# A decoder layer: state-space scan, quantised linear layers, mixture of experts

A Trainium2 kernel in Tile, and a series of changes to it. Each change is traced through the code, then its result is given.

The kernel runs three phases over four batches of 512 tokens. `phase_scan` normalises and projects each batch, then for each of eight channel chunks runs a gated selective scan over sixteen states with `tensor_tensor_scan`, sums the states in PSUM through identity matmuls, and after the chunks stores their output projection plus the residual to `x1` in DRAM. `phase_quant` reloads it into `xres` and applies two smoothed, 8-bit-rounded linear layers whose integers are multiplied in bf16. `phase_moe` computes top-two routing weights and accumulates sixteen routed and four shared expert slices in four PSUM banks. No semaphore is written by hand: dependencies between tile accesses and the slot counts (`bufs`) of each tag order the engines and DMAs.

## The inputs

The reference program's inputs, by name, type and shape:

~~~text
x: float32 [4, 512, 512]
fside_BxS2xS2_0: float32 [4, 512, 512]
ctx_1024: float32 [4, 512, 256]
L0_attn_in_proj_weight: float32 [2048, 512]
L0_attn_conv1d_weight: float32 [1024, 1, 4]
L0_attn_x_proj_weight: float32 [160, 1024]
L0_attn_dt_proj_weight: float32 [1024, 128]
L0_attn_dt_proj_bias: float32 [1024]
L0_attn_A_log: float32 [1024, 16]
L0_attn_D: float32 [1024]
L0_attn_out_proj_weight: float32 [512, 1024]
L0_ffn_gate_w: float32 [16, 512]
L0_ffn_w1: float32 [16, 128, 512]
L0_ffn_w2: float32 [16, 512, 128]
L0_ffn_w3: float32 [16, 128, 512]
L0_ffn_ws_gate: float32 [512, 512]
L0_ffn_ws_up: float32 [512, 512]
L0_ffn_ws_down: float32 [512, 512]
L0_ffn_shared_gate_w: float32 [1, 512]
~~~

## The kernel

This version passes the check below.

~~~python
from contextlib import ExitStack
import concourse.bass as bass
import concourse.tile as tile
from concourse import mybir
from concourse.masks import make_identity
from concourse._compat import with_exitstack
F32 = mybir.dt.float32
BF16 = mybir.dt.bfloat16
U32 = mybir.dt.uint32
AF = mybir.ActivationFunctionType
ALU = mybir.AluOpType
AX = mybir.AxisListType
PSUM = bass.MemoryType.PSUM
DRAM = bass.MemoryType.DRAM
P = 128
B = 4
L = 512
DM = 512
NT = L // P
NK = DM // P
DI = 1024
NC = DI // P
DS = 16
DTR = 128
DC = 4
NG = 2
I2 = 256
E = 16
NE = 20
EPS_LN = 1e-5
EPS_Q = 1e-6
QMAX = 127.0
MAGIC = 12582912.0
class Kernel:
    def __init__(self, ctx, tc, args):
        self.tc, self.nc = tc, tc.nc
        for name, ap in args.items():
            setattr(self, name, ap)
        nc = self.nc
        self.const = ctx.enter_context(tc.tile_pool(name="const", bufs=1))
        self.dram = ctx.enter_context(tc.tile_pool(name="dram", bufs=1, space=DRAM))
        self.small = ctx.enter_context(tc.tile_pool(name="small", bufs=2))
        self.ident = self.const.tile([P, P], F32, name="ident")
        make_identity(nc, self.ident)
        self.identb = self.const.tile([P, P], BF16, name="identb")
        nc.vector.tensor_copy(self.identb, self.ident)
        self.half = self.const.tile([P, 4], F32, name="half")
        nc.gpsimd.memset(self.half, 0.5)
        self.mhalf = self.const.tile([P, 4], F32, name="mhalf")
        nc.gpsimd.memset(self.mhalf, -0.5)
    def layernorm(self, out, x):
        nc, small = self.nc, self.small
        stats = small.tile([P, NT, 6], F32, name="ln_stats")
        mv = small.tile([P, NT, 2], F32, name="ln_mv")
        rstd = small.tile([P, NT], F32, name="ln_rstd")
        for t in range(NT):
            nc.vector.bn_stats(stats[:, t, :], x[:, t, :])
            nc.vector.bn_aggr(mv[:, t, :], stats[:, t, :])
        nc.vector.tensor_scalar_add(rstd, mv[:, :, 1], EPS_LN)
        nc.gpsimd.tensor_tensor(rstd, rstd, self.mhalf, ALU.pow)
        for t in range(NT):
            nc.vector.tensor_scalar(
                out[:, t, :], x[:, t, :], mv[:, t, 0:1], rstd[:, t : t + 1], ALU.subtract, ALU.mult
            )
    def bcast_row(self, ps, cols):
        for j, col in enumerate(cols):
            self.nc.tensor.matmul(
                ps[:, j * P : (j + 1) * P], col.to_broadcast([P, P]), self.ident, start=True, stop=True
            )
    def phase_scan(self):
        nc, tc = self.nc, self.tc
        with ExitStack() as ctx:
            w = ctx.enter_context(tc.tile_pool(name="w1", bufs=1))
            sb = ctx.enter_context(tc.tile_pool(name="sb1", bufs=2))
            self.sb = sb
            self.ps = ctx.enter_context(tc.tile_pool(name="ps1", bufs=2, space=PSUM))
            self.convw_sb = w.tile([P, NC, DC], F32, name="convw_sb")
            nc.sync.dma_start(self.convw_sb, self.convw)
            self.bdt_sb = w.tile([P, NC], F32, name="bdt_sb")
            nc.sync.dma_start(self.bdt_sb, self.bdt)
            self.dskip_sb = w.tile([P, NC], F32, name="dskip_sb")
            nc.sync.dma_start(self.dskip_sb, self.dskip)
            self.a_sb = w.tile([P, NC, DS], F32, name="a_sb")
            nc.sync.dma_start(self.a_sb, self.alog)
            state = self.scan_front(0)
            self.scan_gate(state)
            self.wx_sb = w.tile([P, NC, DTR + 2 * DS], F32, name="wx_sb")
            nc.sync.dma_start(self.wx_sb, self.wx)
            self.wdt_sb = w.tile([P, DI], F32, name="wdt_sb")
            nc.sync.dma_start(self.wdt_sb, self.wdt)
            self.wout_sb = w.tile([P, NC, DM], F32, name="wout_sb")
            nc.sync.dma_start(self.wout_sb, self.wout)
            nc.scalar.activation(self.a_sb, self.a_sb, AF.Exp)
            nc.vector.tensor_scalar_mul(self.a_sb, self.a_sb, -1.0)
            self.scan_project(state)
            for g in range(DS // NG):
                self.scan_bcast(state, g)
            for b in range(B):
                after = None
                for c in range(NC):
                    if c == NC - 2 and b + 1 < B:
                        after = self.scan_front(b + 1)
                    if c == NC - 1 and after:
                        self.scan_gate(after)
                        self.scan_project(after)
                    self.scan_chunk(state, c, after if c == NC - 1 else None)
                self.scan_back(state)
                state = after
    def scan_front(self, b):
        nc, sb = self.nc, self.sb
        xin = sb.tile([P, NT, DM], F32, name="xin", bufs=1)
        nc.sync.dma_start(xin, self.x[b].rearrange("(t p) d -> p t d", p=P))
        self.layernorm(xin, xin)
        xnT = sb.tile([P, NK, L], F32, name="xnT", bufs=1)
        for k in range(NK):
            tp = self.ps.tile([P, L], F32, name="tp", tag="mm", bufs=4)
            for t in range(NT):
                nc.tensor.transpose(tp[:, t * P : (t + 1) * P], xin[:, t, k * P : (k + 1) * P], self.ident)
            nc.scalar.copy(xnT[:, k, :], tp)
        us = []
        for c in range(NC):
            pj = self.in_proj(xnT, c)
            u = sb.tile([P, L], F32, name="u", bufs=16)
            cw = self.convw_sb
            nc.scalar.activation(u, pj, AF.Copy, scale=cw[:, c, DC - 1 : DC])
            for j in range(1, DC):
                nc.vector.scalar_tensor_tensor(
                    u[:, j:], pj[:, : L - j], cw[:, c, DC - 1 - j : DC - j], u[:, j:], ALU.mult, ALU.add
                )
            nc.scalar.activation(u, u, AF.Silu)
            us.append(u)
        return {"b": b, "xnT": xnT, "u": us, "bc": {}}
    def in_proj(self, xnT, c):
        nc = self.nc
        win = self.sb.tile([P, NK, P], F32, name="win", bufs=3)
        nc.sync.dma_start(win, self.win[c])
        pj = self.ps.tile([P, L], F32, name="pj", tag="mm", bufs=4)
        for k in range(NK):
            nc.tensor.matmul(pj, win[:, k, :], xnT[:, k, :], start=(k == 0), stop=(k == NK - 1))
        return pj
    def scan_gate(self, st):
        st["gz"] = []
        for c in range(NC):
            pj = self.in_proj(st["xnT"], NC + c)
            gz = self.sb.tile([P, L], F32, name="gz", bufs=9)
            self.nc.scalar.activation(gz, pj, AF.Silu)
            st["gz"].append(gz)
    def scan_project(self, st):
        nc, sb = self.nc, self.sb
        pdt = self.ps.tile([P, L], F32, name="pdt", tag="mm", bufs=4)
        for c in range(NC):
            nc.tensor.matmul(pdt, self.wx_sb[:, c, 0:DTR], st["u"][c], start=(c == 0), stop=(c == NC - 1))
        dt = sb.tile([P, L], F32, name="dt", bufs=1)
        nc.scalar.copy(dt, pdt)
        pbc = self.ps.tile([P, L], F32, name="pbc", tag="mm", bufs=4)
        for c in range(NC):
            nc.tensor.matmul(
                pbc[: 2 * DS], self.wx_sb[:, c, DTR:], st["u"][c], start=(c == 0), stop=(c == NC - 1)
            )
        rows = sb.tile([2 * DS, L], F32, name="rows", bufs=1)
        nc.scalar.copy(rows, pbc[: 2 * DS])
        st["dt"], st["rows"] = dt, rows
    def scan_bcast(self, st, g):
        nc = self.nc
        bc = self.sb.tile([P, 2, NG, L], F32, name="bc", bufs=DS // NG)
        for s in range(2):
            for j in range(NG):
                r = s * DS + g * NG + j
                pb = self.ps.tile([P, L], F32, name="pb", tag="mm", bufs=4)
                nc.tensor.matmul(
                    pb, self.ident[: 2 * DS, r : r + 1].to_broadcast([2 * DS, P]), st["rows"], start=True, stop=True
                )
                nc.scalar.copy(bc[:, s, j, :], pb)
        st["bc"][g] = bc
    def scan_chunk(self, st, c, after):
        nc, sb = self.nc, self.sb
        u = st["u"][c]
        pd = self.ps.tile([P, L], F32, name="pd", tag="mm", bufs=4)
        nc.tensor.matmul(pd, self.wdt_sb[:, c * P : (c + 1) * P], st["dt"], start=True, stop=True)
        bias = self.bdt_sb[:, c : c + 1]
        e = sb.tile([P, L], F32, name="sp_e")
        w = sb.tile([P, L], F32, name="sp_w")
        delta = sb.tile([P, L], F32, name="delta")
        nc.scalar.activation(e, pd, AF.Abs, bias=bias)
        nc.scalar.activation(delta, pd, AF.Relu, bias=bias)
        nc.scalar.activation(e, e, AF.Exp, scale=-1.0)
        nc.vector.tensor_scalar_add(w, e, 1.0)
        nc.vector.scalar_tensor_tensor(e, w, -1.0, e, ALU.add, ALU.subtract)
        nc.scalar.activation(w, w, AF.Ln)
        nc.vector.tensor_sub(e, delta, e)
        nc.vector.tensor_add(delta, e, w)
        du = sb.tile([P, L], F32, name="du")
        nc.vector.tensor_mul(du, delta, u)
        py = self.ps.tile([P, L], F32, name="py", bufs=2)
        for g in range(DS // NG):
            bc = st["bc"][g]
            da = sb.tile([P, NG, L], F32, name="da")
            nc.gpsimd.memset(da[:, :, 0:1], 0.0)
            for j in range(NG):
                n = g * NG + j
                nc.scalar.activation(da[:, j, 1:], delta[:, 1:], AF.Exp, scale=self.a_sb[:, c, n : n + 1])
            h = sb.tile([P, NG, L], F32, name="h", bufs=3)
            nc.vector.tensor_mul(h, bc[:, 0], du.unsqueeze(1).to_broadcast([P, NG, L]))
            hf = h.rearrange("p j l -> p (j l)")
            nc.vector.tensor_tensor_scan(hf, da.rearrange("p j l -> p (j l)"), hf, 0.0, ALU.mult, ALU.add)
            nc.vector.tensor_mul(h, h, bc[:, 1])
            for j in range(NG):
                n = g * NG + j
                nc.tensor.matmul(py, self.ident, h[:, j, :], start=(n == 0), stop=(n == DS - 1))
            if after is not None:
                self.scan_bcast(after, g)
        nc.vector.scalar_tensor_tensor(u, u, self.dskip_sb[:, c : c + 1], py, ALU.mult, ALU.add)
        nc.vector.tensor_mul(u, u, st["gz"][c])
    def scan_back(self, st):
        nc, sb, b = self.nc, self.sb, st["b"]
        for t in range(NT):
            xr = sb.tile([P, DM], F32, name="xr", tag="sp_w")
            nc.sync.dma_start(xr, self.x[b, t * P : (t + 1) * P, :])
            po = self.ps.tile([P, DM], F32, name="po", bufs=2)
            for c in range(NC):
                nc.tensor.matmul(
                    po, st["u"][c][:, t * P : (t + 1) * P], self.wout_sb[:, c, :], start=(c == 0), stop=(c == NC - 1)
                )
            nc.vector.tensor_add(xr, xr, po)
            nc.sync.dma_start(self.x1[b * NT + t], xr)
    def phase_quant(self):
        nc, tc = self.nc, self.tc
        with ExitStack() as ctx:
            self.sb = sb = ctx.enter_context(tc.tile_pool(name="sb2", bufs=2))
            self.ps = ctx.enter_context(tc.tile_pool(name="ps2", bufs=2, space=PSUM))
            for b in range(B):
                x = self.xres[:, b * NT : (b + 1) * NT, :]
                for t in range(NT):
                    nc.sync.dma_start(x[:, t, :], self.x1[b * NT + t])
                fw = sb.tile([P, 4, DM], F32, name="fw")
                nc.sync.dma_start(fw, self.fside[b].rearrange("(o p) d -> p o d", p=P))
                fwT = sb.tile([P, NK, DM], F32, name="fwT")
                nc.sync.dma_start(fwT, self.fsideT[b].rearrange("(k p) o -> p k o", p=P))
                cw = sb.tile([P, 4, I2], F32, name="cw")
                nc.sync.dma_start(cw, self.ctxw[b].rearrange("(o p) i -> p o i", p=P))
                cwT = sb.tile([P, I2 // P, DM], F32, name="cwT")
                nc.sync.dma_start(cwT, self.ctxwT[b].rearrange("(k p) o -> p k o", p=P))
                xn = sb.tile([P, NT, DM], F32, name="xn")
                self.layernorm(xn, x)
                a = sb.tile([P, NT, I2], F32, name="a")
                def gated(t, ph, xsc, wsc):
                    h = sb.tile([P, DM], F32, name="hq")
                    nc.vector.scalar_tensor_tensor(h, ph, xsc, wsc, ALU.mult, ALU.mult)
                    g = sb.tile([P, I2], F32, name="gq")
                    nc.scalar.activation(g, h[:, :I2], AF.Silu)
                    nc.vector.tensor_mul(a[:, t, :], g, h[:, I2:])
                def added(t, ph, xsc, wsc):
                    h = sb.tile([P, DM], F32, name="hq")
                    nc.vector.scalar_tensor_tensor(h, ph, xsc, wsc, ALU.mult, ALU.mult)
                    nc.vector.tensor_add(x[:, t, :], x[:, t, :], h)
                self.quant_linear(xn, fw, fwT, DM, gated)
                self.quant_linear(a, cw, cwT, I2, added)
    def quant_linear(self, x, w, wT, width, take):
        nc, sb, small = self.nc, self.sb, self.small
        nk = width // P
        amx = small.tile([P, NK], F32, name="amx")[:, :nk]
        for k in range(nk):
            tp = self.ps.tile([P, L], F32, name="tp", tag="mm", bufs=2)
            for t in range(NT):
                nc.tensor.transpose(tp[:, t * P : (t + 1) * P], x[:, t, k * P : (k + 1) * P], self.ident)
            nc.vector.tensor_reduce(amx[:, k : k + 1], tp, AX.X, ALU.max, apply_absolute_value=True)
        amw = small.tile([P, NK], F32, name="amw")[:, :nk]
        nc.vector.tensor_reduce(amw, wT, AX.X, ALU.max, apply_absolute_value=True)
        s = small.tile([P, NK], F32, name="s")[:, :nk]
        rs = small.tile([P, NK], F32, name="rs")[:, :nk]
        nc.vector.tensor_scalar_max(amx, amx, EPS_Q)
        nc.vector.tensor_scalar_max(amw, amw, EPS_Q)
        nc.vector.reciprocal(amw, amw)
        nc.vector.tensor_mul(s, amx, amw)
        nc.gpsimd.tensor_tensor(s, s, self.half[:, :nk], ALU.pow)
        nc.vector.tensor_scalar_max(s, s, EPS_Q)
        nc.vector.reciprocal(rs, s)
        def row(cols, name):
            ps = self.ps.tile([P, L], F32, name="ps_" + name, tag="mm", bufs=2)
            self.bcast_row(ps, cols)
            out = sb.tile([P, L], F32, name=name, bufs=1)
            nc.scalar.copy(out[:, : len(cols) * P], ps[:, : len(cols) * P])
            return out[:, : len(cols) * P]
        s_row = row([s[:, k : k + 1] for k in range(nk)], "s_row")
        rs_row = row([rs[:, k : k + 1] for k in range(nk)], "rs_row")
        def scales(v, by, name):
            nc.vector.tensor_mul(v, v, by.unsqueeze(1).to_broadcast([P, NT, width]))
            sc = small.tile([P, NT], F32, name=name)
            nc.vector.tensor_reduce(sc, v, AX.X, ALU.max, apply_absolute_value=True)
            nc.vector.tensor_scalar(sc, sc, EPS_Q, 1.0 / QMAX, ALU.max, ALU.mult)
            rsc = small.tile([P, NT], F32, name="r" + name)
            nc.vector.reciprocal(rsc, sc)
            return sc, rsc
        def rounded(v, out):
            nc.vector.tensor_scalar(v, v, -QMAX, MAGIC, ALU.max, ALU.add)
            nc.scalar.activation(out, v, AF.Copy, bias=-MAGIC)
        wsc, rwsc = scales(w, s_row, "wsc")
        wsc_row = row([wsc[:, o : o + 1] for o in range(4)], "wsc_row")
        rwsc_row = row([rwsc[:, o : o + 1] for o in range(4)], "rwsc_row")
        for k in range(nk):
            nc.vector.scalar_tensor_tensor(wT[:, k, :], wT[:, k, :], s[:, k : k + 1], rwsc_row, ALU.mult, ALU.mult)
        nc.vector.tensor_scalar_min(wT, wT, QMAX)
        wqT = sb.tile([P, NK, DM], BF16, name="wqT")[:, :nk, :]
        rounded(wT, wqT)
        xsc, rxsc = scales(x, rs_row, "xsc")
        for t in range(NT):
            nc.vector.tensor_scalar(x[:, t, :], x[:, t, :], rxsc[:, t : t + 1], QMAX, ALU.mult, ALU.min)
        xq = sb.tile([P, NT, DM], BF16, name="xq")[:, :, :width]
        rounded(x, xq)
        xqT = sb.tile([P, NK, L], BF16, name="xqT")[:, :nk, :]
        for k in range(nk):
            tb = self.ps.tile([P, L], BF16, name="tb", bufs=2)
            for t in range(NT):
                nc.tensor.transpose(tb[:, t * P : (t + 1) * P], xq[:, t, k * P : (k + 1) * P], self.identb)
            nc.scalar.copy(xqT[:, k, :], tb)
        for t in range(NT):
            ph = self.ps.tile([P, DM], F32, name="ph", bufs=4)
            for k in range(nk):
                nc.tensor.matmul(
                    ph, xqT[:, k, t * P : (t + 1) * P], wqT[:, k, :], start=(k == 0), stop=(k == nk - 1)
                )
            take(t, ph, xsc[:, t : t + 1], wsc_row)
    def phase_moe(self):
        nc, tc = self.nc, self.tc
        with ExitStack() as ctx:
            wp = ctx.enter_context(tc.tile_pool(name="w3", bufs=1))
            self.sb = sb = ctx.enter_context(tc.tile_pool(name="sb3", bufs=2))
            self.ps = ps = ctx.enter_context(tc.tile_pool(name="ps3", bufs=1, space=PSUM))
            gate = wp.tile([P, NK, E + 1], F32, name="gate")
            nc.sync.dma_start(gate, self.gatew)
            iota = wp.tile([P, E], F32, name="iota")
            nc.gpsimd.iota(
                iota, pattern=[[1, E]], base=0, channel_multiplier=0, allow_small_or_imprecise_dtypes=True
            )
            w13, w2 = [], []
            for e in range(NE):
                a = wp.tile([P, 2, NK, P], F32, name=f"w13_{e}")
                nc.sync.dma_start(a, self.w13[e])
                c = wp.tile([P, DM], F32, name=f"w2_{e}")
                nc.sync.dma_start(c, self.w2[e])
                w13.append(a)
                w2.append(c)
            for b in range(B):
                x = self.xres[:, b * NT : (b + 1) * NT, :]
                xn = sb.tile([P, NT, DM], F32, name="xn3", bufs=1)
                self.layernorm(xn, x)
                xnT = sb.tile([P, NK, L], F32, name="xnT3")
                for k in range(NK):
                    tp = ps.tile([P, L], F32, name="tp", tag="g", bufs=2)
                    for t in range(NT):
                        nc.tensor.transpose(tp[:, t * P : (t + 1) * P], xn[:, t, k * P : (k + 1) * P], self.ident)
                    nc.vector.tensor_copy(xnT[:, k, :], tp)
                comb = self.route(xnT, gate, iota)
                acc = [ps.tile([P, DM], F32, name=f"acc{t}") for t in range(NT)]
                for e in range(NE):
                    pg = ps.tile([P, L], F32, name="pg", tag="g", bufs=2)
                    pu = ps.tile([P, L], F32, name="pu")
                    for i, pp in enumerate((pg, pu)):
                        for k in range(NK):
                            nc.tensor.matmul(
                                pp, w13[e][:, i, k, :], xnT[:, k, :], start=(k == 0), stop=(k == NK - 1)
                            )
                    pc = ps.tile([P, L], F32, name="pc")
                    ec = min(e, E)
                    self.bcast_row(pc, [comb[:, t, ec : ec + 1] for t in range(NT)])
                    g = sb.tile([P, L], F32, name="g")
                    nc.scalar.activation(g, pg, AF.Silu)
                    hm = sb.tile([P, L], F32, name="hm", bufs=3)
                    nc.vector.tensor_mul(g, g, pu)
                    nc.vector.tensor_mul(hm, g, pc)
                    for t in range(NT):
                        nc.tensor.matmul(
                            acc[t], hm[:, t * P : (t + 1) * P], w2[e], start=(e == 0), stop=(e == NE - 1)
                        )
                for t in range(NT):
                    o = sb.tile([P, DM], F32, name="o")
                    nc.vector.tensor_add(o, x[:, t, :], acc[t])
                    nc.sync.dma_start(self.out[b, t * P : (t + 1) * P, :], o)
    def route(self, xnT, gate, iota):
        nc, sb = self.nc, self.small
        pl = self.ps.tile([P, L], F32, name="pl", tag="g", bufs=2)
        for t in range(NT):
            for k in range(NK):
                nc.tensor.matmul(
                    pl[:, t * P : t * P + E + 1],
                    xnT[:, k, t * P : (t + 1) * P],
                    gate[:, k, :],
                    start=(k == 0),
                    stop=(k == NK - 1),
                )
        lg = sb.tile([P, NT, E + 1], F32, name="lg")
        nc.vector.tensor_copy(lg, pl.rearrange("p (t c) -> p t c", c=P)[:, :, : E + 1])
        comb = sb.tile([P, NT, E + 1], F32, name="comb")
        sg = sb.tile([P, NT], F32, name="sg")
        nc.scalar.activation(sg, lg[:, :, E], AF.Exp, scale=-1.0)
        nc.vector.tensor_scalar_add(sg, sg, 1.0)
        nc.vector.reciprocal(comb[:, :, E], sg)
        m = sb.tile([P, NT], F32, name="rt_m")
        nc.vector.tensor_reduce(m, lg[:, :, :E], AX.X, ALU.max, negate=True)
        p = sb.tile([P, NT, E], F32, name="rt_p")
        nc.vector.tensor_add(p, lg[:, :, :E], m.unsqueeze(2).to_broadcast([P, NT, E]))
        nc.scalar.activation(p, p, AF.Exp)
        nc.vector.tensor_reduce(m, p, AX.X, ALU.add)
        nc.vector.reciprocal(m, m)
        nc.vector.tensor_mul(p, p, m.unsqueeze(2).to_broadcast([P, NT, E]))
        top = sb.tile([P, NT, 8], F32, name="rt_top")
        idx = sb.tile([P, NT, 8], U32, name="rt_idx")
        idf = sb.tile([P, NT, 2], F32, name="rt_idf")
        for t in range(NT):
            nc.vector.max(top[:, t, :], p[:, t, :])
            nc.vector.max_index(idx[:, t, :], top[:, t, :], p[:, t, :])
        nc.vector.tensor_copy(idf, idx[:, :, 0:2])
        nc.vector.tensor_add(m, top[:, :, 0], top[:, :, 1])
        nc.vector.reciprocal(m, m)
        nc.vector.tensor_mul(top[:, :, 0:2], top[:, :, 0:2], m.unsqueeze(2).to_broadcast([P, NT, 2]))
        for t in range(NT):
            for i in range(2):
                to = comb[:, t, :E] if i == 0 else p[:, t, :]
                nc.vector.tensor_scalar(
                    to, iota, idf[:, t, i : i + 1], top[:, t, i : i + 1], ALU.is_equal, ALU.mult
                )
        nc.vector.tensor_add(comb[:, :, :E], comb[:, :, :E], p)
        return comb
    def run(self, ctx):
        self.x1 = self.dram.tile([B * NT, P, DM], F32, name="x1")
        self.phase_scan()
        res = ctx.enter_context(self.tc.tile_pool(name="res", bufs=1))
        self.xres = res.tile([P, B * NT, DM], F32, name="xres")
        self.phase_quant()
        self.phase_moe()
@with_exitstack
def decoder_layer(ctx: ExitStack, tc: tile.TileContext, args):
    Kernel(ctx, tc, args).run(ctx)
def _laid_out(i):
    import numpy as np
    ins = {}
    ins["x"] = i["x"]
    ins["win"] = i["L0_attn_in_proj_weight"].reshape(2 * NC, P, NK, P).transpose(0, 3, 2, 1)
    ins["convw"] = i["L0_attn_conv1d_weight"].reshape(NC, P, DC).transpose(1, 0, 2)
    ins["wx"] = i["L0_attn_x_proj_weight"].reshape(DTR + 2 * DS, NC, P).transpose(2, 1, 0)
    ins["wdt"] = i["L0_attn_dt_proj_weight"].T
    ins["bdt"] = i["L0_attn_dt_proj_bias"].reshape(NC, P).T
    ins["alog"] = i["L0_attn_A_log"].reshape(NC, P, DS).transpose(1, 0, 2)
    ins["dskip"] = i["L0_attn_D"].reshape(NC, P).T
    ins["wout"] = i["L0_attn_out_proj_weight"].reshape(DM, NC, P).transpose(2, 1, 0)
    ins["fside"] = i["fside_BxS2xS2_0"]
    ins["fsideT"] = i["fside_BxS2xS2_0"].transpose(0, 2, 1)
    ins["ctxw"] = i["ctx_1024"]
    ins["ctxwT"] = i["ctx_1024"].transpose(0, 2, 1)
    gate = np.concatenate([i["L0_ffn_gate_w"], i["L0_ffn_shared_gate_w"]])
    ins["gatew"] = gate.reshape(E + 1, NK, P).transpose(2, 1, 0)
    w1 = np.concatenate([i["L0_ffn_w1"], i["L0_ffn_ws_gate"].reshape(NE - E, P, DM)])
    w3 = np.concatenate([i["L0_ffn_w3"], i["L0_ffn_ws_up"].reshape(NE - E, P, DM)])
    ins["w13"] = np.stack([w1, w3], 1).reshape(NE, 2, P, NK, P).transpose(0, 4, 1, 3, 2)
    down = i["L0_ffn_ws_down"].T.reshape(NE - E, P, DM)
    ins["w2"] = np.concatenate([i["L0_ffn_w2"].transpose(0, 2, 1), down])
    return {name: np.ascontiguousarray(a) for name, a in ins.items()}
def kernel(**inputs):
    import numpy as np
    import concourse.bacc as bacc
    from concourse.bass_utils import run_bass_kernel_spmd
    ins = _laid_out({name: np.asarray(a) for name, a in inputs.items()})
    nc = bacc.Bacc("TRN2", target_bir_lowering=False, num_devices=1)
    args = {
        name: nc.dram_tensor(f"in_{name}", a.shape, mybir.dt.from_np(a.dtype), kind="ExternalInput").ap()
        for name, a in ins.items()
    }
    args["out"] = nc.dram_tensor("out_0", (B, L, DM), F32, kind="ExternalOutput").ap()
    with tile.TileContext(nc) as tc:
        decoder_layer(tc, args)
    r = run_bass_kernel_spmd(nc, [{f"in_{name}": a for name, a in ins.items()}], core_ids=[0])
    return r.results[0]["out_0"]
~~~

## The check

Each version is built for the chip and then run in the instruction-level simulator with its race detector on. The run must end, and the outputs must be finite and agree with the reference within bounds. A version can fail by a data race (a PSUM bank conflict among them), a semaphore race, a deadlock, NaN or inf, wrong values, a read of memory that it has not written, or a refusal by the build. The simulator fills memory that was never written with NaN and refuses most reads of bytes that still belong to an earlier tile. Tile gives a tile its slot at its first write; tiles of one tag take their slots in the order in which the code first writes them, while other ready work may be reordered; a deadlock over slots is found when the kernel is built.

## Change 1, to the kernel above

~~~diff
--- before.py
+++ after.py
@@ -83,7 +83,6 @@
             self.a_sb = w.tile([P, NC, DS], F32, name="a_sb")
             nc.sync.dma_start(self.a_sb, self.alog)
             state = self.scan_front(0)
-            self.scan_gate(state)
             self.wx_sb = w.tile([P, NC, DTR + 2 * DS], F32, name="wx_sb")
             nc.sync.dma_start(self.wx_sb, self.wx)
             self.wdt_sb = w.tile([P, DI], F32, name="wdt_sb")
@@ -101,7 +100,6 @@
                     if c == NC - 2 and b + 1 < B:
                         after = self.scan_front(b + 1)
                     if c == NC - 1 and after:
-                        self.scan_gate(after)
                         self.scan_project(after)
                     self.scan_chunk(state, c, after if c == NC - 1 else None)
                 self.scan_back(state)
@@ -117,34 +115,28 @@
             for t in range(NT):
                 nc.tensor.transpose(tp[:, t * P : (t + 1) * P], xin[:, t, k * P : (k + 1) * P], self.ident)
             nc.scalar.copy(xnT[:, k, :], tp)
-        us = []
-        for c in range(NC):
-            pj = self.in_proj(xnT, c)
-            u = sb.tile([P, L], F32, name="u", bufs=16)
-            cw = self.convw_sb
-            nc.scalar.activation(u, pj, AF.Copy, scale=cw[:, c, DC - 1 : DC])
-            for j in range(1, DC):
-                nc.vector.scalar_tensor_tensor(
-                    u[:, j:], pj[:, : L - j], cw[:, c, DC - 1 - j : DC - j], u[:, j:], ALU.mult, ALU.add
-                )
-            nc.scalar.activation(u, u, AF.Silu)
-            us.append(u)
-        return {"b": b, "xnT": xnT, "u": us, "bc": {}}
-    def in_proj(self, xnT, c):
-        nc = self.nc
-        win = self.sb.tile([P, NK, P], F32, name="win", bufs=3)
-        nc.sync.dma_start(win, self.win[c])
-        pj = self.ps.tile([P, L], F32, name="pj", tag="mm", bufs=4)
-        for k in range(NK):
-            nc.tensor.matmul(pj, win[:, k, :], xnT[:, k, :], start=(k == 0), stop=(k == NK - 1))
-        return pj
-    def scan_gate(self, st):
-        st["gz"] = []
-        for c in range(NC):
-            pj = self.in_proj(st["xnT"], NC + c)
-            gz = self.sb.tile([P, L], F32, name="gz", bufs=9)
-            self.nc.scalar.activation(gz, pj, AF.Silu)
-            st["gz"].append(gz)
+        accs, us, gzs = [], [], []
+        for c in range(2 * NC):
+            win = sb.tile([P, NK, P], F32, name="win", bufs=4)
+            nc.sync.dma_start(win, self.win[c])
+            pj = self.ps.tile([P, L], F32, name="pj", tag="mm", bufs=4)
+            for k in range(NK):
+                nc.tensor.matmul(pj, win[:, k, :], xnT[:, k, :], start=(k == 0), stop=(k == NK - 1))
+            if c < NC:
+                u = sb.tile([P, L], F32, name="u", bufs=11)
+                cw = self.convw_sb
+                nc.scalar.activation(u, pj, AF.Copy, scale=cw[:, c, DC - 1 : DC])
+                for j in range(1, DC):
+                    nc.vector.scalar_tensor_tensor(
+                        u[:, j:], pj[:, : L - j], cw[:, c, DC - 1 - j : DC - j], u[:, j:], ALU.mult, ALU.add
+                    )
+                nc.scalar.activation(u, u, AF.Silu)
+                us.append(u)
+            else:
+                gz = sb.tile([P, L], F32, name="gz", bufs=9)
+                nc.scalar.activation(gz, pj, AF.Silu)
+                gzs.append(gz)
+        return {"b": b, "u": us, "gz": gzs, "bc": {}}
     def scan_project(self, st):
         nc, sb = self.nc, self.sb
         pdt = self.ps.tile([P, L], F32, name="pdt", tag="mm", bufs=4)
@@ -180,15 +172,16 @@
         bias = self.bdt_sb[:, c : c + 1]
         e = sb.tile([P, L], F32, name="sp_e")
         w = sb.tile([P, L], F32, name="sp_w")
+        r = sb.tile([P, L], F32, name="sp_r", bufs=1)
         delta = sb.tile([P, L], F32, name="delta")
         nc.scalar.activation(e, pd, AF.Abs, bias=bias)
         nc.scalar.activation(delta, pd, AF.Relu, bias=bias)
         nc.scalar.activation(e, e, AF.Exp, scale=-1.0)
         nc.vector.tensor_scalar_add(w, e, 1.0)
-        nc.vector.scalar_tensor_tensor(e, w, -1.0, e, ALU.add, ALU.subtract)
+        nc.vector.scalar_tensor_tensor(r, w, -1.0, e, ALU.add, ALU.subtract)
         nc.scalar.activation(w, w, AF.Ln)
-        nc.vector.tensor_sub(e, delta, e)
-        nc.vector.tensor_add(delta, e, w)
+        nc.vector.tensor_sub(r, delta, r)
+        nc.vector.tensor_add(delta, r, w)
         du = sb.tile([P, L], F32, name="du")
         nc.vector.tensor_mul(du, delta, u)
         py = self.ps.tile([P, L], F32, name="py", bufs=2)
@@ -214,7 +207,7 @@
     def scan_back(self, st):
         nc, sb, b = self.nc, self.sb, st["b"]
         for t in range(NT):
-            xr = sb.tile([P, DM], F32, name="xr", tag="sp_w")
+            xr = sb.tile([P, DM], F32, name="xr")
             nc.sync.dma_start(xr, self.x[b, t * P : (t + 1) * P, :])
             po = self.ps.tile([P, DM], F32, name="po", bufs=2)
             for c in range(NC):
~~~

The change merges `scan_gate` and `in_proj` into `scan_front`, sets `u` to 11 slots and `win` to 4, adds `sp_r`, and gives `xr` its own tag. Two things are to be checked: whether every `u` of the next batch can get a slot before `scan_back` releases the current ones, and whether nine `gz` slots suffice with the gates written before chunk `NC - 2`.

`u` has 11 slots. Batch 0 holds 8 of them until `scan_back`, after chunk 7, has read every `st["u"][c]` for all four `t`. `scan_front(b + 1)` stands before chunk 6. Its first three `u` tiles take the remaining slots, and the fourth, for c = 3, waits.

The `AF.Copy` activation that first writes `u` is also a reader of `pj`. So the `pj` tiles of c = 3, 4, 5 and 6 get their matmuls and then hold all four `mm` slots. `pj` of c = 7 waits, and `pd` of chunk 6 comes later under the same tag. Without `pd`, chunks 6 and 7 never finish `u[6]` and `u[7]` of batch 0. Two `po` tiles hold both `po` slots for those terms, t = 2 and 3 never start, and no old `u` is released. The circle is closed.

Nine `gz` slots are no obstacle: chunks 0 to 5 return their gates, 9 − 2 = 7 new ones fit, and the eighth would hold one `mm` slot while chunk 6 uses another. The build ends in a deadlock over `u` and `mm`.

Verdict: it deadlocks.

Result: the version deadlocked.

~~~text
DeadlockException: Deadlock detected!
Tile xr_1610 (needed by I-1611, InstDMACopy from kernel.py::211) is waiting for a slot of tag 'xr' (without tag= or offset=, a tile's tag is its name) of pool 'sb1' (bufs=2); all of that tag's slots are held by xr_1584, xr_1597.
Tile xin_3420 (needed by I-3421, InstDMACopy from kernel.py::110) is waiting for a slot of tag 'xin' (without tag= or offset=, a tile's tag is its name) of pool 'sb1' (bufs=1); all of that tag's slots are held by xin_2230.
Tile po_1612 (needed by I-1613, InstMatmult from kernel.py::214) is waiting for a slot of tag 'po' (without tag= or offset=, a tile's tag is its name) of pool 'ps1' (bufs=2); all of that tag's slots are held by po_1586, po_1599.
[cut]
~~~

## Change 2, to the kernel above

~~~diff
--- before.py
+++ after.py
@@ -83,7 +83,6 @@
             self.a_sb = w.tile([P, NC, DS], F32, name="a_sb")
             nc.sync.dma_start(self.a_sb, self.alog)
             state = self.scan_front(0)
-            self.scan_gate(state)
             self.wx_sb = w.tile([P, NC, DTR + 2 * DS], F32, name="wx_sb")
             nc.sync.dma_start(self.wx_sb, self.wx)
             self.wdt_sb = w.tile([P, DI], F32, name="wdt_sb")
@@ -101,7 +100,6 @@
                     if c == NC - 2 and b + 1 < B:
                         after = self.scan_front(b + 1)
                     if c == NC - 1 and after:
-                        self.scan_gate(after)
                         self.scan_project(after)
                     self.scan_chunk(state, c, after if c == NC - 1 else None)
                 self.scan_back(state)
@@ -117,34 +115,28 @@
             for t in range(NT):
                 nc.tensor.transpose(tp[:, t * P : (t + 1) * P], xin[:, t, k * P : (k + 1) * P], self.ident)
             nc.scalar.copy(xnT[:, k, :], tp)
-        us = []
-        for c in range(NC):
-            pj = self.in_proj(xnT, c)
-            u = sb.tile([P, L], F32, name="u", bufs=16)
-            cw = self.convw_sb
-            nc.scalar.activation(u, pj, AF.Copy, scale=cw[:, c, DC - 1 : DC])
-            for j in range(1, DC):
-                nc.vector.scalar_tensor_tensor(
-                    u[:, j:], pj[:, : L - j], cw[:, c, DC - 1 - j : DC - j], u[:, j:], ALU.mult, ALU.add
-                )
-            nc.scalar.activation(u, u, AF.Silu)
-            us.append(u)
-        return {"b": b, "xnT": xnT, "u": us, "bc": {}}
-    def in_proj(self, xnT, c):
-        nc = self.nc
-        win = self.sb.tile([P, NK, P], F32, name="win", bufs=3)
-        nc.sync.dma_start(win, self.win[c])
-        pj = self.ps.tile([P, L], F32, name="pj", tag="mm", bufs=4)
-        for k in range(NK):
-            nc.tensor.matmul(pj, win[:, k, :], xnT[:, k, :], start=(k == 0), stop=(k == NK - 1))
-        return pj
-    def scan_gate(self, st):
-        st["gz"] = []
-        for c in range(NC):
-            pj = self.in_proj(st["xnT"], NC + c)
-            gz = self.sb.tile([P, L], F32, name="gz", bufs=9)
-            self.nc.scalar.activation(gz, pj, AF.Silu)
-            st["gz"].append(gz)
+        accs, us, gzs = [], [], []
+        for c in range(2 * NC):
+            win = sb.tile([P, NK, P], F32, name="win", bufs=4)
+            nc.sync.dma_start(win, self.win[c])
+            pj = self.ps.tile([P, L], F32, name="pj", tag="mm", bufs=4)
+            for k in range(NK):
+                nc.tensor.matmul(pj, win[:, k, :], xnT[:, k, :], start=(k == 0), stop=(k == NK - 1))
+            if c < NC:
+                u = sb.tile([P, L], F32, name="u", bufs=11)
+                cw = self.convw_sb
+                nc.scalar.activation(u, pj, AF.Copy, scale=cw[:, c, DC - 1 : DC])
+                for j in range(1, DC):
+                    nc.vector.scalar_tensor_tensor(
+                        u[:, j:], pj[:, : L - j], cw[:, c, DC - 1 - j : DC - j], u[:, j:], ALU.mult, ALU.add
+                    )
+                nc.scalar.activation(u, u, AF.Silu)
+                us.append(u)
+            else:
+                gz = sb.tile([P, L], F32, name="gz", bufs=9)
+                nc.scalar.activation(gz, pj, AF.Silu)
+                gzs.append(gz)
+        return {"b": b, "u": us, "gz": gzs, "bc": {}}
     def scan_project(self, st):
         nc, sb = self.nc, self.sb
         pdt = self.ps.tile([P, L], F32, name="pdt", tag="mm", bufs=4)
@@ -180,15 +172,16 @@
         bias = self.bdt_sb[:, c : c + 1]
         e = sb.tile([P, L], F32, name="sp_e")
         w = sb.tile([P, L], F32, name="sp_w")
+        r = sb.tile([P, L], F32, name="sp_r", bufs=1)
         delta = sb.tile([P, L], F32, name="delta")
         nc.scalar.activation(e, pd, AF.Abs, bias=bias)
         nc.scalar.activation(delta, pd, AF.Relu, bias=bias)
         nc.scalar.activation(e, e, AF.Exp, scale=-1.0)
         nc.vector.tensor_scalar_add(w, e, 1.0)
-        nc.vector.scalar_tensor_tensor(e, w, -1.0, e, ALU.add, ALU.subtract)
+        nc.vector.scalar_tensor_tensor(r, w, -1.0, e, ALU.add, ALU.subtract)
         nc.scalar.activation(w, w, AF.Ln)
-        nc.vector.tensor_sub(e, delta, e)
-        nc.vector.tensor_add(delta, e, w)
+        nc.vector.tensor_sub(r, delta, r)
+        nc.vector.tensor_add(delta, r, w)
         du = sb.tile([P, L], F32, name="du")
         nc.vector.tensor_mul(du, delta, u)
         py = self.ps.tile([P, L], F32, name="py", bufs=2)
~~~

The change folds the gate projection into `scan_front`, sets `u` to 11 slots and `win` to 4, and adds a one-slot `sp_r` to `scan_chunk`; `xr` keeps tag `sp_w`. Two things are to be checked: whether the `gz` tiles of two batches can share nine slots, and whether the `mm` slots keep turning over while new `u` tiles wait for `scan_back`.

Batch 0 writes eight gates into nine `gz` slots. The gates of the next batch are written before chunk 6, when chunks 0 to 5 return six and chunks 6 and 7 still hold two. Seven new gates fit. The eighth would wait with its `pj` in one `mm` slot, leaving three for `pd` of chunk 6, whose last multiply returns a gate. Nine slots can be shared.

Each `pj` of c < `NC` is released from `mm` only after the `AF.Copy` activation that first writes its `u` and the shifted taps that follow. `u` has 11 slots, and batch 0 keeps 8 until `scan_back`. Three new `u` tiles fit, so from c = 3 the activation has no slot. `pj` of c = 3, 4, 5 and 6 then hold all four `mm` slots, and `pj` of c = 7 stands before `pd` of chunk 6 in that tag.

No `pd` means no final `u[6]` or `u[7]`. In `scan_back` the first two `po` tiles keep both `po` slots, lacking those terms, so t = 2 and 3 read nothing and the 8 old `u` tiles stay. `u` waits for `mm`, and `mm` waits for `u`.

Verdict: it deadlocks.

Result: the version deadlocked.

~~~text
DeadlockException: Deadlock detected!
Tile xin_3420 (needed by I-3421, InstDMACopy from kernel.py::110) is waiting for a slot of tag 'xin' (without tag= or offset=, a tile's tag is its name) of pool 'sb1' (bufs=1); all of that tag's slots are held by xin_2230.
Tile po_1612 (needed by I-1613, InstMatmult from kernel.py::214) is waiting for a slot of tag 'po' (without tag= or offset=, a tile's tag is its name) of pool 'ps1' (bufs=2); all of that tag's slots are held by po_1586, po_1599.
Tile u_1130 (needed by I-1131, InstActivation from kernel.py::128) is waiting for a slot of tag 'u' (without tag= or offset=, a tile's tag is its name) of pool 'sb1' (bufs=11); all of that tag's slots are held by u_1091, u_1104, u_1117, u_143, u_156, u_169, u_182, u_195, u_208, u_221, u_234.
[cut]
~~~

## Change 3, to the kernel above

~~~diff
--- before.py
+++ after.py
@@ -83,7 +83,7 @@
             self.a_sb = w.tile([P, NC, DS], F32, name="a_sb")
             nc.sync.dma_start(self.a_sb, self.alog)
             state = self.scan_front(0)
-            self.scan_gate(state)
+            self.scan_conv(state, range(NC))
             self.wx_sb = w.tile([P, NC, DTR + 2 * DS], F32, name="wx_sb")
             nc.sync.dma_start(self.wx_sb, self.wx)
             self.wdt_sb = w.tile([P, DI], F32, name="wdt_sb")
@@ -95,31 +95,43 @@
             self.scan_project(state)
             for g in range(DS // NG):
                 self.scan_bcast(state, g)
+            before = after = None
             for b in range(B):
-                after = None
                 for c in range(NC):
-                    if c == NC - 2 and b + 1 < B:
+                    if c == 0:
+                        self.scan_gate(state, range(0, 2))
+                    elif c == 1:
+                        self.scan_gate(state, range(2, 5))
+                    elif c == 2:
+                        self.scan_gate(state, range(5, NC))
+                    elif c == 3 and b + 1 < B:
                         after = self.scan_front(b + 1)
-                    if c == NC - 1 and after:
-                        self.scan_gate(after)
+                        self.scan_conv(after, range(0, 4))
+                    elif c == 4 and after:
+                        self.scan_conv(after, range(4, NC))
+                    elif c == 5 and after:
                         self.scan_project(after)
                     self.scan_chunk(state, c, after if c == NC - 1 else None)
-                self.scan_back(state)
-                state = after
+                    if c == 0 and before:
+                        self.scan_back(before)
+                before, state, after = state, after, None
+            self.scan_back(before)
     def scan_front(self, b):
         nc, sb = self.nc, self.sb
         xin = sb.tile([P, NT, DM], F32, name="xin", bufs=1)
         nc.sync.dma_start(xin, self.x[b].rearrange("(t p) d -> p t d", p=P))
         self.layernorm(xin, xin)
-        xnT = sb.tile([P, NK, L], F32, name="xnT", bufs=1)
+        xnT = sb.tile([P, NK, L], F32, name="xnT", bufs=2)
         for k in range(NK):
             tp = self.ps.tile([P, L], F32, name="tp", tag="mm", bufs=4)
             for t in range(NT):
                 nc.tensor.transpose(tp[:, t * P : (t + 1) * P], xin[:, t, k * P : (k + 1) * P], self.ident)
             nc.scalar.copy(xnT[:, k, :], tp)
-        us = []
-        for c in range(NC):
-            pj = self.in_proj(xnT, c)
+        return {"b": b, "xnT": xnT, "u": [], "gz": [], "bc": {}}
+    def scan_conv(self, st, chunks):
+        nc, sb = self.nc, self.sb
+        for c in chunks:
+            pj = self.in_proj(st["xnT"], c)
             u = sb.tile([P, L], F32, name="u", bufs=16)
             cw = self.convw_sb
             nc.scalar.activation(u, pj, AF.Copy, scale=cw[:, c, DC - 1 : DC])
@@ -128,8 +140,7 @@
                     u[:, j:], pj[:, : L - j], cw[:, c, DC - 1 - j : DC - j], u[:, j:], ALU.mult, ALU.add
                 )
             nc.scalar.activation(u, u, AF.Silu)
-            us.append(u)
-        return {"b": b, "xnT": xnT, "u": us, "bc": {}}
+            st["u"].append(u)
     def in_proj(self, xnT, c):
         nc = self.nc
         win = self.sb.tile([P, NK, P], F32, name="win", bufs=3)
@@ -138,11 +149,10 @@
         for k in range(NK):
             nc.tensor.matmul(pj, win[:, k, :], xnT[:, k, :], start=(k == 0), stop=(k == NK - 1))
         return pj
-    def scan_gate(self, st):
-        st["gz"] = []
-        for c in range(NC):
+    def scan_gate(self, st, chunks):
+        for c in chunks:
             pj = self.in_proj(st["xnT"], NC + c)
-            gz = self.sb.tile([P, L], F32, name="gz", bufs=9)
+            gz = self.sb.tile([P, L], F32, name="gz", bufs=6)
             self.nc.scalar.activation(gz, pj, AF.Silu)
             st["gz"].append(gz)
     def scan_project(self, st):
@@ -150,7 +160,7 @@
         pdt = self.ps.tile([P, L], F32, name="pdt", tag="mm", bufs=4)
         for c in range(NC):
             nc.tensor.matmul(pdt, self.wx_sb[:, c, 0:DTR], st["u"][c], start=(c == 0), stop=(c == NC - 1))
-        dt = sb.tile([P, L], F32, name="dt", bufs=1)
+        dt = sb.tile([P, L], F32, name="dt")
         nc.scalar.copy(dt, pdt)
         pbc = self.ps.tile([P, L], F32, name="pbc", tag="mm", bufs=4)
         for c in range(NC):
@@ -199,7 +209,7 @@
             for j in range(NG):
                 n = g * NG + j
                 nc.scalar.activation(da[:, j, 1:], delta[:, 1:], AF.Exp, scale=self.a_sb[:, c, n : n + 1])
-            h = sb.tile([P, NG, L], F32, name="h", bufs=3)
+            h = sb.tile([P, NG, L], F32, name="h")
             nc.vector.tensor_mul(h, bc[:, 0], du.unsqueeze(1).to_broadcast([P, NG, L]))
             hf = h.rearrange("p j l -> p (j l)")
             nc.vector.tensor_tensor_scan(hf, da.rearrange("p j l -> p (j l)"), hf, 0.0, ALU.mult, ALU.add)
~~~

The change spreads gating, convolution and projection over the chunk loop, delays `scan_back` into the next batch, and resizes `xnT`, `gz`, `dt` and `h`. Two things are to be checked: whether six `gz` slots cover every gate written ahead of its `scan_chunk`, and whether the delayed `scan_back` releases its `u` tiles before `scan_conv` needs their slots.

Gates 0 and 1 are written before chunk 0, gates 2 to 4 before chunk 1, and gates 5 to 7 before chunk 2. Gates 0 to 5 fill the six slots. Gates 6 and 7 reuse those that chunks 0 and 1 release with `nc.vector.tensor_mul(u, u, st["gz"][c])`. Both chunks stand earlier in the code, and their `pd` tiles come before those gates' `pj` tiles under `mm`, so the wait ends. Each chunk finds its gate already in the list. In the code, the next batch writes its first gates after all eight have been read.

`u` has 16 slots, two batches of eight. While batch b runs, `scan_back(before)` follows chunk 0 and reads only finished tiles of batch b − 1. `scan_conv` for b + 1 starts at c = 3, so its eight tiles take the slots of b − 1, or the eight still free at b = 0.

The two `dt` slots cover the `dt` that chunks 5 to 7 read and the one projected at c = 5. `xnT` gains 8 KiB and `dt` 2, while `gz` gives up 6 and `h` 4, so `sb1` stays at 176 KiB.

Verdict: it passes the check.

Result: the version passed the check.
